# Causal attention block followed by a routed expert feed-forward layer

A Trainium2 kernel in raw Bass, and a series of changes to it. Each change is traced through the code, then its result is given.

The kernel runs in raw engine programs, one per queue, ordered by explicit semaphores. An attention part takes tokens in blocks of `T` = 256: SP loads `x` into the two halves of `xin`, DVE, Pool, PE and ACT normalise, transpose, score, exponentiate and sum in a software pipeline of eight head pairs per block, with two blocks per loop trip. Each finished block is scattered by Pool into the DRAM buffer `rows`, grouped by expert, and pad rows fill the gaps. The feed-forward part then reads `rows` in tiles of 256 tokens through a table of row and expert, and Pool scatters the results to `out`. Single buffers such as `xn` are reused per block, so each overwrite has to be ordered behind the earlier readers by a counted wait.

## The inputs

The reference program's inputs, by name, type and shape:

~~~text
L0_attn_x: float32 [32, 256, 128]
L0_attn_w_kv_down: float32 [128, 128]
L0_attn_w_kv_up: float32 [128, 2048]
L0_attn_w_q: float32 [128, 1024]
L0_attn_w_out: float32 [1024, 128]
L0_ffn_centroids: float32 [8, 128]
L0_ffn_gamma: float32 [8, 128]
L0_ffn_beta: float32 [8, 128]
L0_ffn_W1: float32 [8, 512, 128]
L0_ffn_b1: float32 [8, 512]
L0_ffn_W2: float32 [8, 128, 512]
L0_ffn_b2: float32 [8, 128]
~~~

## The kernel

This version passes the check below. Parts that the changes do not touch are left out, as marked.

~~~python
from contextlib import ExitStack
import concourse.bass as bass
from concourse import mybir
ALU = mybir.AluOpType
ACT = mybir.ActivationFunctionType
AX = mybir.AxisListType
F32 = mybir.dt.float32
F32R = mybir.dt.float32r
BF16 = mybir.dt.bfloat16
U32 = mybir.dt.uint32
I32 = mybir.dt.int32
P = 128
EPS = 1e-5
MASKED = -3.0e38
C_RSTD = 128
C_SHIFT = 129
C_RSTD2 = 130
C_SCORE = 131
C_ID = 132
ROW = 136
NOWHERE = 1 << 20
QCOLS = ((0, P), (P, 3 * P))
def block_kernel(nc, x, wd_t, wup, wq_t, wo, cent_t, gamma_t, beta_t, ffn_w, out):
    ntok, C = x.shape
    T = 256
    NB = ntok // T
    HD = wup.shape[1] // 2
    D = 64
    NH = HD // D
    E = cent_t.shape[1]
    FB = ffn_w.shape[2] // (2 * P)
    PAIRS = NH // 2
    SLOTS = 2 * PAIRS
    ITERS = NB // 2
    PAD = 2 * T
    REGION = ntok + T
    TILES = ntok // T + E - 1
    TILES += -TILES % 8
    assert C == P and PAIRS == 8 and NB % 2 == 0 and ITERS >= 2
    rows = nc.dram_tensor("routed_rows", [E * REGION + T, ROW], F32, kind="Internal").ap()
    with ExitStack() as ctx:
        def sb(name, shape, dt=F32):
            return ctx.enter_context(nc.sbuf_tensor(name, shape, dt))
        def ps(name, shape, dt=F32):
            return ctx.enter_context(nc.psum_tensor(name, shape, dt))
        def sem(name):
            return ctx.enter_context(nc.semaphore(name))
# ... lines 48 to 126 left out
        S = {n: sem(n) for n in names.split()}
        FU = 8
        W1W = FB * P + FB
        WW = W1W + FB * P + 1
# ... lines 131 to 172 left out
        def hinted_loop(eng, first, end):
            return nc.Fori(first, end, engines=bass.OrderedEngineSet([eng.engine]), hint_back_edge=True)
        def ffn_phases(eng, slot):
            for s in range(FU):
                slot(0, 0, s, lambda lag: s >= lag)
            with hinted_loop(eng, 1, TILES // FU) as it:
                m0 = eng.snap(it * FU)
                n0 = eng.snap(it * 16)
                for s in range(FU):
                    slot(m0, n0, s, lambda lag: True)
            for s in range(5):
                slot(TILES, TILES // FU * 16, s, lambda lag: s < lag)
        def pad(eng, experts):
            eng.wait_ge(S["ends_ready"], 1)
            for e in experts:
                row = eng.value_load(ends[0:1, e:e + 1], min_val=0, max_val=(e + 1) * REGION - PAD)
                eng.dma_start(rows[bass.ds(row, PAD), :].rearrange("(t p) c -> p t c", p=P),
                              padr[:]).then_inc(S["pad_stored"], 16)
        def ffn_sp(sp):
            sp.wait_ge(S["table_ready"], 1)
            def slot(m0, n0, s, live):
                if not live(0):
                    return
                if live(FU):
                    sp.wait_ge(stored[s], n0 + n0)
                row = sp.value_load(table[0:1, bass.ds(m0 + s, 1), 0], min_val=0, max_val=E * REGION)
                if s == 0 and not live(FU):
                    sp.wait_ge(S["rows_written"], 16 + 32 * NB)
                    sp.wait_ge(S["pad_stored"], 16 * E)
                sp.dma_start(fin[:, s], rows[bass.ds(row, T), :].rearrange("(t p) c -> p t c", p=P)
                             ).then_inc(f_loaded[s], 16)
            ffn_phases(sp, slot)
        def ffn_pe(pe):
            mm = nc.tensor.matmul
            def slot(m0, n0, s, live):
                if live(1):
                    pe.wait_ge(S["nt_ready"], m0 + s)
                    pe.wait_ge(S["wst_ready"], m0 + s)
                    if live(2):
                        pe.wait_ge(S["relu_a"], m0 + s - 1)
                        pe.wait_ge(S["relu_d"], m0 + s - 1)
                    for j in range(FB):
                        last = mm(psH[:, j, :], wst[:, (s - 1) % 4, j * P:(j + 1) * P], nt[:, (s - 1) % 2, :],
                                  start=True, stop=True)
                    last.then_inc(S["h_done"], 1)
                if live(3):
                    pe.wait_ge(S["yt_ready"], m0 + s - 2)
                    if live(4):
                        pe.wait_ge(S["g_steps"], 2 * (m0 + s - 3))
                    for t in range(2):
                        last = nc.tensor.transpose(psO[:, t, 0:P], yt[:, t * P:(t + 1) * P], ident[:])
                    last.then_inc(S["y_tr"], 1)
                if live(0):
                    pe.wait_ge(S["nn_ready"], m0 + s + 1)
                    if live(1):
                        pe.wait_ge(S["nt_ready"], m0 + s)
                    for t in range(2):
                        last = nc.tensor.transpose(psN[:, t * P:(t + 1) * P], nn[:, t, :], ident[:])
                    last.then_inc(S["n_tr"], 1)
                if live(2):
                    pe.wait_ge(S["relu_a"], m0 + s - 1)
                    pe.wait_ge(S["relu_d"], m0 + s - 1)
                    if live(3):
                        pe.wait_ge(S["yt_ready"], m0 + s - 2)
                    for j in range(FB):
                        a = W1W + j * P
                        last = mm(psY[:, 0, :], wst[:, (s - 2) % 4, a:a + P], hid[:, s % 2, j, :],
                                  start=(j == 0), stop=(j == FB - 1))
                    last.then_inc(S["yt_done"], 1)
# ... lines 242 to 246 left out
            def slot(m0, n0, s, live):
                if live(0):
                    if live(4):
                        act.wait_ge(S["yt_done"], m0 + s - 3)
                        act.wait_ge(S["yt_ready"], m0 + s - 3)
                        act.wait_ge(S["relu_d"], m0 + s - 3)
                    e = act.value_load(table[0:1, bass.ds(m0 + s, 1), 1], min_val=0, max_val=E - 1)
                    nc.scalar.activation(wst[:, s % 4, :], wx[:, bass.ds(e, 1), :].rearrange("p a c -> p (a c)"),
                                         ACT.Copy).then_inc(S["wst_ready"], 1)
                    act.wait_ge(f_loaded[s], n0 + 16)
                    nc.scalar.activation(ea[:, s, :], fin[:, s, :, C_SCORE], ACT.Exp,
                                         scale=-1.0).then_inc(S["exp_done"], 1)
                    act.wait_ge(S["n_tr"], m0 + s + 1)
                    if live(2):
                        act.wait_ge(S["h_done"], m0 + s - 1)
                    nc.scalar.activation(nt[:, s % 2, :], psN[:, 0:T], ACT.Copy).then_inc(S["nt_ready"], 1)
                if live(1):
                    act.wait_ge(S["h_done"], m0 + s)
                    if live(3):
                        act.wait_ge(S["yt_done"], m0 + s - 2)
                    w = wst[:, (s - 1) % 4, :]
                    for j in range(2):
                        last = nc.scalar.activation(hid[:, (s - 1) % 2, j, :], psH[:, j, :], ACT.Relu,
                                                    bias=w[:, FB * P + j:FB * P + j + 1])
                    last.then_inc(S["relu_a"], 1)
                if live(2):
                    act.wait_ge(S["yt_done"], m0 + s - 1)
                    if live(3):
                        act.wait_ge(S["y_tr"], m0 + s - 2)
                    nc.scalar.activation(yt[:], psY[:, 0, :], ACT.Identity,
                                         bias=wst[:, (s - 2) % 4, WW - 1:WW]).then_inc(S["yt_ready"], 1)
            ffn_phases(act, slot)
        def ffn_dve(dve):
            v = nc.vector
            k = [0]
            def link(ins):
                k[0] += 1
                ins.then_inc(S["table_steps"], 1)
                dve.wait_ge(S["table_steps"], k[0])
            dve.wait_ge(S["dest_ready"], NB)
            last_base = base[:, NB % 2, :]
            link(v.tensor_tensor(cnt[:], last_base, regb[:], ALU.subtract))
            link(v.tensor_scalar(cnti[:, 0, :], cnt[:], float(T - 1), None, ALU.add))
            link(v.tensor_single_scalar(cnti[:, 1, :], cnti[:, 0, :], 8, ALU.arith_shift_right))
            link(v.tensor_copy(ntile[:], cnti[:, 1, :]))
            src = ntile[:]
            for n, d in enumerate((1, 2, 4)):
                v.tensor_copy(csum[:, n, 0:d], src[:, 0:d])
                link(v.tensor_tensor(csum[:, n, d:E], src[:, d:E], src[:, 0:E - d], ALU.add))
                src = csum[:, n, :]
            link(v.tensor_tensor(past[:], tix[:].unsqueeze(2).broadcast_to([P, TILES, E]),
                                 src.unsqueeze(1).broadcast_to([P, TILES, E]), ALU.is_ge))
            v.tensor_reduce(texp[:], past[:], AX.X, ALU.add)
            link(v.tensor_tensor(pastn[:], past[:], ntile[:].unsqueeze(1).broadcast_to([P, TILES, E]), ALU.mult))
            link(v.tensor_reduce(tpre[:], pastn[:], AX.X, ALU.add))
            link(v.tensor_tensor(trow[:, 0, :], tix[:], tpre[:], ALU.subtract))
            link(v.tensor_scalar(trow[:, 1, :], trow[:, 0, :], float(T), None, ALU.mult))
            link(v.scalar_tensor_tensor(trow[:, 2, :], texp[:], float(REGION), trow[:, 1, :], ALU.mult, ALU.add))
            v.tensor_scalar(table[:, :, 0], trow[:, 2, :], float(E * REGION), None, ALU.min)
            v.tensor_scalar(table[:, :, 1], texp[:], float(E - 1), None, ALU.min).then_inc(S["table_ready"], 1)
            def slot(m0, n0, s, live):
                if live(0):
                    dve.wait_ge(f_loaded[s], n0 + 16)
                    for t in range(2):
                        last = v.tensor_scalar(ff[:, s, t, :], fin[:, s, t, 0:P], fin[:, s, t, C_RSTD:C_RSTD + 1],
                                               fin[:, s, t, C_SHIFT:C_SHIFT + 1], ALU.mult, ALU.add)
                    last.then_inc(S["ff_done"], 1)
                if live(0):
                    dve.wait_ge(S["ff_done"], m0 + s + 1)
                    if live(1):
                        dve.wait_ge(S["n_tr"], m0 + s)
                    for t in range(2):
                        last = v.tensor_scalar(nn[:, t, :], ff[:, s, t, :], fin[:, s, t, C_RSTD2:C_RSTD2 + 1], None,
                                               ALU.mult)
                    last.then_inc(S["nn_ready"], 1)
                if live(1):
                    dve.wait_ge(S["h_done"], m0 + s)
                    if live(3):
                        dve.wait_ge(S["yt_done"], m0 + s - 2)
                    w = wst[:, (s - 1) % 4, :]
                    for j in range(2, FB):
                        last = v.tensor_scalar(hid[:, (s - 1) % 2, j, :], psH[:, j, :],
                                               w[:, FB * P + j:FB * P + j + 1], 0.0, ALU.add, ALU.max)
                    last.then_inc(S["relu_d"], 1)
                if live(4):
                    b = s % 2
                    dve.wait_ge(S["grs_ready"], m0 + s - 3)
                    if live(5):
                        dve.wait_ge(S["res_ready"], m0 + s - 4)
                    for t in range(2):
                        last = v.tensor_scalar(on[:, t, :], gg[:, b, t, :], gmv[:, b, t, 0:1], grs[:, b, t:t + 1],
                                               ALU.subtract, ALU.mult)
                    last.then_inc(S["on_ready"], 1)
                if live(3):
                    b, sf = (s - 3) % 2, (s - 3) % FU
                    m = m0 + s - 3
                    dve.wait_ge(S["y_tr"], m + 1)
                    for t in range(2):
                        last = v.scalar_tensor_tensor(gg[:, b, t, :], psO[:, t, 0:P], alpha[:, sf, t:t + 1],
                                                      ff[:, sf, t, :], ALU.mult, ALU.add)
                    last.then_inc(S["g_steps"], 1)
                if live(3):
                    dve.wait_ge(S["g_steps"], 2 * m + 1)
                    for t in range(2):
                        last = v.bn_stats(gst[:, t, :], gg[:, b, t, :])
                    last.then_inc(S["g_steps"], 1)
                if live(0):
                    dve.wait_ge(S["exp_done"], m0 + s + 1)
                    v.tensor_scalar(ea1[:], ea[:, s, :], 1.0, None, ALU.add).then_inc(S["alpha_steps"], 1)
                if live(3):
                    dve.wait_ge(S["g_steps"], 2 * m + 2)
                    v.tensor_copy(carry[:], gst[:, 0, 0:1])
                    for t in range(2):
                        last = v.bn_aggr(gmv[:, b, t, :], gst[:, t, :])
                    last.then_inc(S["gmv_ready"], 1)
                if live(0):
                    dve.wait_ge(S["alpha_steps"], m0 + s + 1)
                    v.reciprocal(alpha[:, s, :], ea1[:])
            ffn_phases(dve, slot)
        def ffn_pool(pool):
            g = nc.gpsimd
            def slot(m0, n0, s, live):
                if live(4):
                    m, b, sf = m0 + s - 4, (s - 4) % 2, (s - 4) % FU
                    pool.wait_ge(S["on_ready"], m + 1)
                    if live(6):
                        pool.wait_ge(stored[(s - 6) % FU], n0 + n0 + (32 if s >= 6 else 0))
                    g.tensor_tensor(res[:, b], on[:], fin[:, sf, :, 0:P], ALU.add).then_inc(S["res_ready"], 1)
                if live(3):
                    m3, b3 = m0 + s - 3, (s - 3) % 2
                    pool.wait_ge(S["gmv_ready"], m3 + 1)
                    g.tensor_tensor(gve[:], gmv[:, b3, :, 1], eps_t[:], ALU.add).then_inc(S["gve_done"], 1)
                    pool.wait_ge(S["gve_done"], m3 + 1)
                    g.tensor_tensor(grs[:, b3, :], gve[:], neg_half[:], ALU.pow).then_inc(S["grs_ready"], 1)
                if live(4):
                    wait_apart(pool, S["res_ready"], m + 1)
                    for t in range(2):
                        g.indirect_dma_start(out, bass.IndirectOffsetOnAxis(
                            ap=fin[:, sf, t, C_ID:C_ID + 1].bitcast(U32), axis=0), res[:, b, t, :], None,
                            bounds_check=ntok - 1, oob_is_err=False).then_inc(stored[sf], 16)
# ... lines 387 to 389 left out
        FFN = {"sp": ffn_sp, "pe": ffn_pe, "act": ffn_act, "dve": ffn_dve, "pool": ffn_pool}
        block = ctx.enter_context(nc.Block())
        def wait_apart(eng, what, value):
            if not isinstance(value, int):
                eng.compute_val(value)
            eng.wait_ge(S["x_loaded"], 16)
            eng.wait_ge(what, value)
        AB_SLOTS = HD // P // 2 - 1
        def setup_slot(s, live):
            return s < AB_SLOTS and not live(s + 1)
        def phases(eng, slot):
            for s in range(SLOTS):
                slot(0, 0, s, lambda lag: s >= lag, lambda d: s // PAIRS >= d)
            if ITERS > 2:
                with hinted_loop(eng, 1, ITERS - 1) as it:
                    g0 = eng.snap(it * SLOTS)
                    b0 = eng.snap(it * 2)
                    for s in range(SLOTS):
                        slot(g0, b0, s, lambda lag: True, lambda d: True)
            for s in range(SLOTS):
                slot((ITERS - 1) * SLOTS, NB - 2, s, lambda lag: True,
                     lambda d: s // PAIRS - d < 2)
            for s in range(SLOTS):
                slot(ITERS * SLOTS, NB, s, lambda lag: s < lag, lambda d: s // PAIRS < d)
        @block.sync
        def _(sp):
            for dst_, src in ((wd_s[:], wd_t), (wup_s[:], wup)):
                sp.dma_start(dst_, src).then_inc(S["w_loaded"], 16)
            def load_x(buf, bpar, b, done):
                src = x[bass.ds(b * T, T), :].rearrange("(t p) c -> p t c", p=P)
                sp.dma_start(buf[:, bpar], src).then_inc(done, 16)
            load_x(xin, 0, 0, S["x_loaded"])
            for dst_, src in ((wq_s[:], wq_t), (wo_s[:], wo)):
                sp.dma_start(dst_, src).then_inc(S["qo_loaded"], 16)
            for dst_, src in ((cent[:], cent_t), (gam[:], gamma_t), (bet[:], beta_t),
                              (wx[:, 0:E // 2], ffn_w[:, 0:E // 2]), (wx[:, E // 2:], ffn_w[:, E // 2:])):
                sp.dma_start(dst_, src).then_inc(S["ffnw_loaded"], 16)
            sp.wait_ge(S["x_loaded"], 16)
            load_x(xin, 1, 1, S["x_loaded"])
            def slot(g0, b0, s, live, live_b):
                r, db = s % PAIRS, s // PAIRS
                if r == 0 and live_b(-2):
                    sp.wait_ge(S["xn_ready"], b0 + db + 1)
                    sp.wait_ge(S["x_loaded"], 16 * (b0 + db + 2))
                    load_x(xin, db, b0 + db + 2, S["x_loaded"])
                if r == 3 and live_b(1):
                    if live_b(2):
                        sp.wait_ge(S["x1_ready"], b0 + db - 1)
                    load_x(xres, (db - 1) % 2, b0 + db - 1, S["xr_loaded"])
                if not live(0) and s == 6:
                    pad(sp, range(0, E // 2))
            phases(sp, slot)
            FFN["sp"](sp)
        @block.tensor
        def _(pe):
            mm = nc.tensor.matmul
            pe.wait_ge(S["w_loaded"], 32)
            for j in range(HD // P):
                if j >= 2:
                    pe.wait_ge(S["kv_copied"], j - 1)
                for kv in range(2):
                    last = mm(psS[:, j % 2, kv * P:(kv + 1) * P],
                              wup_s[:, kv * HD + j * P:kv * HD + (j + 1) * P], wd_s[:], start=True, stop=True)
                last.then_inc(S["kv_done"], 1)
            pe.wait_ge(S["qo_loaded"], 32)
            def head_matrices(j):
                pe.wait_ge(S["kv_copied"], j + 1)
                if j >= 2:
                    pe.wait_ge(S["ab_split"], j - 1)
                for e in range(2):
# ... lines 460 to 465 left out
            def turn_x():
                for t in range(2):
                    last = nc.tensor.transpose(psM[:, t * P:(t + 1) * P], xn[:, t, :], ident[:])
                last.then_inc(S["xn_tr"], 1)
            pe.wait_ge(S["consts_ready"], 1)
            pe.wait_ge(S["xn_ready"], 1)
# ... lines 472 to 478 left out
            def scores(q, tb, xb, freed):
                if freed is not None:
                    pe.wait_ge(S["nmax_ready"], freed)
                nk = (q + 1) * P
                for n, (xx, tt) in enumerate(((xt_hi, t_lo), (xt_lo, t_hi), (xt_hi, t_hi))):
                    last = mm(psQ[q], xx[:, xb, q * P:(q + 1) * P], tt[:, tb, :, 0:nk], start=(n == 0), stop=(n == 2))
                last.then_inc(S["s_ready"], 1)
            def slot(g0, b0, s, live, live_b):
# ... lines 487 to 500 left out
                if live(4):
                    pe.wait_ge(S["norm_ready"], g0 + s - 3)
                    if live(5):
                        pe.wait_ge(S["p_split"], g0 + s - 4)
                    for h in range(2):
                        for k in range(3):
                            last = nc.tensor.transpose(psP[:, h, k * P:(k + 1) * P],
                                                       prob[:, s % 4, h, k * P:(k + 1) * P], ident[:])
                    last.then_inc(S["pt_ready"], 1)
                if setup_slot(s, live):
# ... lines 511 to 517 left out
                if live(5):
                    zb, zx = (s - 5) % 2, ((s - 5) // PAIRS) % 2
                    pe.wait_ge(S["p_split"], g0 + s - 4)
                    if (s - 5) % PAIRS == 0:
                        pe.wait_ge(S["xk_split"], b0 + (s - 5) // PAIRS + 1)
                    if live(6):
                        pe.wait_ge(S["z_split"], g0 + s - 5)
                    terms = ((xk_lo, p_hi), (xk_hi, p_lo), (xk_hi, p_hi))
                    for n, (xx, pp) in enumerate(terms):
                        mm(psZ[:, :, :], xx[:, zx, 0, :], pp[:, zb, :, 0:T], start=(n == 0), stop=False,
                           skip_group_check=True)
                    for n, (xx, pp) in enumerate(terms):
                        last = mm(psZ[:, :, P:T], xx[:, zx, 1, :], pp[:, zb, :, T:384], start=False, stop=(n == 2),
                                  skip_group_check=True)
                    last.then_inc(S["z_ready"], 1)
                if live(6):
# ... lines 534 to 537 left out
                    for h in range(2):
                        hh = 2 * ur + h
                        for n, (bb, zz) in enumerate(((ab_lo, z_hi), (ab_hi, z_lo), (ab_hi, z_hi))):
                            last = mm(psU[:, 0:T], bb[:, hh, 1, :], zz[:, ub, h, :],
                                      start=(ur == 0 and h == 0 and n == 0),
# ... lines 543 to 588 left out
        def _(act):
            cp = lambda o, i: nc.scalar.activation(o, i, ACT.Copy)
            for j in range(HD // P):
                act.wait_ge(S["kv_done"], j + 1)
                nc.scalar.activation(kv_t[:, 0, j, :], psS[:, j % 2, 0:P], ACT.Copy, scale=float(D) ** -0.5)
                cp(kv_t[:, 1, j, :], psS[:, j % 2, P:2 * P]).then_inc(S["kv_copied"], 1)
            def matrices_top(j):
                act.wait_ge(S["ab_done"], j + 1)
                cp(ab_hi[:, 2 * j:2 * j + 2].rearrange("p h m c -> p h (m c)"),
                   psAB[j % 2]).then_inc(S["ab_hi_done"], 1)
            matrices_top(0)
            matrices_top(1)
            def xt_top(par):
                cp(xt_hi[:, par, :], psM[:, 0:T]).then_inc(S["xt_hi_done"], 1)
            act.wait_ge(S["xn_tr"], 1)
            xt_top(0)
            def slot(g0, b0, s, live, live_b):
                r, db = s % PAIRS, s // PAIRS
                def exps(q, lag):
                    pb = (s - lag) % 4
                    a, z = QCOLS[q]
                    act.wait_ge(S["nmax_ready"], 2 * (g0 + s - lag) + 1 + q)
                    for h in range(2):
                        last = nc.scalar.activation(prob[:, pb, h, a:z], nscore[:, (s - lag) % 2, h, a:z], ACT.Exp,
                                                    bias=nmax[:, pb, h, q:q + 1], scale=-1.0,
                                                    accum_out=rsum[:, pb, h, q:q + 1])
                    last.then_inc(S["probs_ready"], 1)
                if r == 2 and live_b(-1):
                    act.wait_ge(S["xn_tr"], b0 + db + 2)
                    if live_b(1):
                        act.wait_ge(S["s_ready"], 2 * PAIRS * (b0 + db))
                    xt_top((db + 1) % 2)
                if r == 4 and live_b(2):
                    act.wait_ge(S["f_tr"], b0 + db - 1)
                    cp(ft[:], psM[:, 0:T]).then_inc(S["ft_ready"], 1)
                if r == 6 and live_b(1):
                    act.wait_ge(S["u_done"], PAIRS * (b0 + db))
                    if live_b(2):
                        act.wait_ge(S["a_tr"], b0 + db - 1)
                    cp(at[:], psU[:, 0:T]).then_inc(S["u_copied"], 1)
                if not live(0) and s == 6:
                    pad(act, range(E // 2, E))
                if not live(0) and s == 7:
                    act.wait_ge(S["bias_done"], E // 2 + 1)
                    for e in range(E):
                        last = nc.scalar.activation(wx[:, e, 0:FB * P], wx[:, e, 0:FB * P], ACT.Copy,
                                                    scale=gam[:, e:e + 1])
                    last.then_inc(S["weights_ready"], 1)
                if live(0):
                    act.wait_ge(S["t_ready"], g0 + s + 1)
                    if live(2):
                        act.wait_ge(S["s_ready"], 2 * (g0 + s - 1))
                    cp(t_hi[:, s % 2], psT[:]).then_inc(S["t_hi_done"], 1)
                if live(4):
                    act.wait_ge(S["pt_ready"], g0 + s - 3)
                    if live(6):
                        act.wait_ge(S["z_ready"], g0 + s - 5)
                    cp(p_hi[:, s % 2], psP[:, :, 0:384]).then_inc(S["p_hi_done"], 1)
                if setup_slot(s, live):
                    matrices_top(2 * s + 2)
                    matrices_top(2 * s + 3)
                if live(2):
                    exps(1, 2)
                if live(1):
                    exps(0, 1)
                if live(5):
                    act.wait_ge(S["z_ready"], g0 + s - 4)
                    if live(7):
                        act.wait_ge(S["u_done"], g0 + s - 6)
                    cp(z_hi[:, (s - 5) % 2], psZ[:]).then_inc(S["z_hi_done"], 1)
            phases(act, slot)
            FFN["act"](act)
        @block.vector
        def _(dve):
            v = nc.vector
            def stats(src, st, st_done):
                for t in range(2):
                    last = v.bn_stats(st[:, t, :], src(t))
                last.then_inc(st_done, 1)
            def aggregate(st, mv, st_done, mv_done, n):
                wait_apart(dve, st_done, n)
                for t in range(2):
                    last = v.bn_aggr(mv[:, t, :], st[:, t, :])
                last.then_inc(mv_done, 1)
            def normalise(dst_, src, mv, rs, done):
                for t in range(2):
                    last = v.tensor_scalar(dst_(t), src(t), mv[:, t, 0:1], rs(t), ALU.subtract, ALU.mult)
                last.then_inc(done, 1)
            def prep_stats(par, n):
                dve.wait_ge(S["x_loaded"], 16 * n)
                stats(lambda t: xin[:, par, t, :], st1, S["st1_done"])
            def prep_turned(par, n):
                dve.wait_ge(S["xt_hi_done"], n)
                v.tensor_tensor(xt_lo[:, par, :], psM[:, 0:T], xt_hi[:, par, :].bitcast(F32),
                                ALU.subtract).then_inc(S["x_split"], 1)
# ... lines 684 to 686 left out
            dve.wait_ge(S["rs1_done"], 1)
            normalise(lambda t: xn[:, t, :], lambda t: xin[:, 0, t, :], mv1, lambda t: rs1[:, t:t + 1], S["xn_ready"])
            def matrices_rest(j):
                dve.wait_ge(S["ab_hi_done"], j + 1)
# ... lines 691 to 696 left out
            def slot(g0, b0, s, live, live_b):
                misc_early(g0, b0, s, live, live_b)
                route(b0, s, live_b, 0)
                if live(0):
                    dve.wait_ge(S["t_hi_done"], g0 + s + 1)
                    v.tensor_tensor(t_lo[:, s % 2], psT[:], t_hi[:, s % 2].bitcast(F32),
                                    ALU.subtract).then_inc(S["t_split"], 1)
                route(b0, s, live_b, 1)
                if setup_slot(s, live):
                    matrices_rest(2 * s + 2)
                    matrices_rest(2 * s + 3)
                def score_max(q):
                    p1, n1 = (s - 1) % 4, (s - 1) % 2
                    a, z = QCOLS[q]
                    wait_apart(dve, S["s_ready"], 2 * (g0 + s - 1) + 1 + q)
                    for h in range(2):
                        last = v.tensor_tensor_reduce(nscore[:, n1, h, a:z], psQ[q][:, h, :], mask[:, a:z],
                                                      -1.0, -MASKED, ALU.add, ALU.min, nmax[:, p1, h, q:q + 1])
                    last.then_inc(S["nmax_ready"], 1)
                if live(1):
                    score_max(0)
                route(b0, s, live_b, 2)
                if live(4):
                    dve.wait_ge(S["p_hi_done"], g0 + s - 3)
                    v.tensor_tensor(p_lo[:, s % 2], psP[:, :, 0:384], p_hi[:, s % 2].bitcast(F32),
                                    ALU.subtract).then_inc(S["p_split"], 1)
                route(b0, s, live_b, 3)
                if live(1):
                    score_max(1)
                route(b0, s, live_b, 4)
                if live(2):
                    p2 = (s - 2) % 4
                    dve.wait_ge(S["probs_ready"], 2 * (g0 + s - 1))
                    v.reciprocal(rinv[:, p2].rearrange("p h q -> p (h q)"),
                                 rsum[:, p2].rearrange("p h q -> p (h q)")).then_inc(S["rinv_ready"], 1)
                misc_late(g0, b0, s, live, live_b)
                if live(5):
                    dve.wait_ge(S["z_hi_done"], g0 + s - 4)
                    v.tensor_tensor(z_lo[:, (s - 5) % 2], psZ[:], z_hi[:, (s - 5) % 2].bitcast(F32),
                                    ALU.subtract).then_inc(S["z_split"], 1)
            def route(b0, s, live_b, k):
# ... lines 738 to 744 left out
                if r == 5:
# ... lines 746 to 748 left out
                    elif k == 1:
                        dve.wait_ge(S["argmax_steps"], 3 * n + 1)
                        for t in range(2):
                            last = v.scalar_tensor_tensor(hitr[:, t, :], scv[:, t, :], best[:, t:t + 1], rev_e[:],
                                                          ALU.is_ge, ALU.mult)
                        last.then_inc(S["argmax_steps"], 1)
                    elif k == 2:
# ... lines 756 to 762 left out
                else:
# ... lines 764 to 766 left out
                    if k == 0:
                        dve.wait_ge(S["ranked"], n + 1)
                        v.tensor_tensor(dsv, scv, base[:, db, :].unsqueeze(1).broadcast_to([P, 2, E]), ALU.add)
                        v.tensor_tensor(base[:, 1 - db, :], psM[:, 2 * E:3 * E], base[:, db, :],
                                        ALU.add).then_inc(S["dest_steps"], 1)
                    elif k == 1:
                        dve.wait_ge(S["dest_steps"], 3 * n + 1)
                        v.tensor_tensor(dsel[:], dsv, oh[:], ALU.mult).then_inc(S["dest_steps"], 1)
                    elif k == 2:
                        dve.wait_ge(S["dest_steps"], 3 * n + 2)
# ... lines 777 to 780 left out
            def misc_early(g0, b0, s, live, live_b):
# ... lines 782 to 794 left out
                if r == 4 and live_b(2):
                    n = b0 + db - 1
                    dve.wait_ge(S["r3_steps"], 6 * n - 4)
                    v.scalar_tensor_tensor(pay[:, db, :, C_SHIFT], mv3[:, :, 0], -1.0, pay[:, db, :, C_RSTD],
                                           ALU.mult, ALU.mult)
                    v.tensor_copy(pay[:, db, :, C_ID].bitcast(U32), idf[:, db, :])
                    v.tensor_scalar(idf[:, 1 - db, :], idf[:, db, :], float(T), None, ALU.add)
# ... lines 802 to 826 left out
        def _(pool):
            g = nc.gpsimd
            def inv_sqrt(dst_, ve, src, mv_done, ve_done, done, n):
                pool.wait_ge(mv_done, n)
                g.tensor_tensor(ve[:], src, eps_t[:], ALU.add).then_inc(ve_done, 1)
                pool.wait_ge(ve_done, n)
                g.tensor_tensor(dst_, ve[:], neg_half[:], ALU.pow).then_inc(done, 1)
            def prep_split(par, n):
                wait_apart(pool, S["xn_ready"], n)
                g.tensor_copy(xk_hi[:, par], xn[:]).then_inc(S["xk_hi_done"], 1)
                pool.wait_ge(S["xk_hi_done"], n)
                g.tensor_tensor(xk_lo[:, par], xn[:], xk_hi[:, par].bitcast(F32),
                                ALU.subtract).then_inc(S["xk_split"], 1)
            steps = ctx.enter_context(nc.semaphore("const_steps"))
            nst = [0]
            def step(ins):
                nst[0] += 1
                ins.then_inc(steps, 1)
                pool.wait_ge(steps, nst[0])
            step(g.memset(neg_half[:], -0.5))
            step(g.memset(eps_t[:], EPS))
            inv_sqrt(rs1[:], ve1, mv1[:, :, 1], S["mv1_done"], S["ve1_done"], S["rs1_done"], 1)
            step(g.memset(ident[:], 0.0))
            step(g.affine_select(ident[:], ident[:], [[-1, P]], ALU.not_equal, 1.0, base=0, channel_multiplier=1))
            step(g.memset(onesb[:], 1.0))
            step(g.memset(mask[:], 0.0))
            for a in (0, T):
                step(g.affine_select(mask[:, a:a + P], mask[:, a:a + P], [[-1, P]], ALU.is_ge, MASKED, base=0,
                                     channel_multiplier=1))
            step(g.affine_select(before[:], onesb[:], [[1, P]], ALU.is_gt, 0.0, base=0, channel_multiplier=-1))
            step(g.iota(iota_i[:], [[-1, E]], base=E, channel_multiplier=0))
            step(g.tensor_copy(rev_e[:], iota_i[:]))
            step(g.iota(iota_i[:], [[REGION, E]], base=0, channel_multiplier=0))
            step(g.tensor_copy(base[:, 0, :], iota_i[:]))
            step(g.tensor_copy(regb[:], iota_i[:]))
            step(g.iota(tixi[:], [[1, TILES]], base=0, channel_multiplier=0))
            step(g.tensor_copy(tix[:], tixi[:]))
            step(g.memset(padr[:], 0.0))
            g.memset(padr[:, :, C_ID:C_ID + 1].bitcast(U32), NOWHERE).then_inc(S["pads_ready"], 1)
            step(g.iota(iota_i[:, 0:2], [[P, 2]], base=0, channel_multiplier=1))
            g.tensor_copy(idf[:, 0, :], iota_i[:, 0:2]).then_inc(S["consts_ready"], 1)
            pool.wait_ge(S["pads_ready"], 1)
            pool.dma_start(rows[E * REGION:E * REGION + T, :].rearrange("(t p) c -> p t c", p=P),
                           padr[:, 0:2]).then_inc(S["rows_written"], 16)
            prep_split(0, 1)
            def normalise(dst_, src, mv, rs, done):
                for t in range(2):
                    last = g.tensor_scalar(dst_(t), src(t), mv[:, t, 0:1], rs(t), ALU.subtract, ALU.mult)
                last.then_inc(done, 1)
            def prep_rstd(n):
                inv_sqrt(rs1[:], ve1, mv1[:, :, 1], S["mv1_done"], S["ve1_done"], S["rs1_done"], n)
            def prep_norm(par, n):
                wait_apart(pool, S["rs1_done"], n)
                pool.wait_ge(S["xk_split"], n - 1)
                normalise(lambda t: xn[:, t, :], lambda t: xin[:, par, t, :], mv1,
                          lambda t: rs1[:, t:t + 1], S["xn_ready"])
            def slot(g0, b0, s, live, live_b):
                r, db = s % PAIRS, s // PAIRS
                if r == 0 and not live(s + 1) and not live_b(1):
                    prep_rstd(2)
                    prep_norm(1, 2)
                if live(2):
                    p2 = (s - 2) % 4
                    pool.wait_ge(S["rinv_ready"], g0 + s - 1)
                    for q, (a, z) in enumerate(((0, P), (P, 384))):
                        pr = prob[:, p2, :, a:z]
                        last = g.tensor_tensor(pr, pr, rinv[:, p2, :, q:q + 1].broadcast_to([P, 2, z - a]), ALU.mult)
                    last.then_inc(S["norm_ready"], 1)
                if r == 0 and live_b(2):
                    inv_sqrt(rs2[:], ve2, mv2[:, :, 1], S["mv2_done"], S["ve2_done"], S["rs2_done"], b0 + db - 1)
                if r == 1 and live_b(2):
                    n = b0 + db - 1
                    pool.wait_ge(S["a_norm"], n)
                    pool.wait_ge(S["xr_loaded"], 16 * n)
                    g.tensor_tensor(pay[:, db, :, 0:P], an[:], xres[:, db], ALU.add).then_inc(S["x1_ready"], 1)
                k = [6 * (b0 + db - 2) + (0 if r == 2 else 2)]
                def link(ins):
                    k[0] = k[0] + 1
                    ins.then_inc(S["r3_steps"], 1)
                    pool.wait_ge(S["r3_steps"], k[0])
                rs3 = pay[:, db, :, C_RSTD]
                if r == 2 and live_b(2):
                    n = b0 + db - 2
                    pool.wait_ge(S["mv3_done"], n + 1)
                    link(g.tensor_tensor(ve3[:], mv3[:, :, 1], eps_t[:], ALU.add))
                    g.tensor_tensor(rs3, ve3[:], neg_half[:], ALU.pow).then_inc(S["r3_steps"], 1)
                    wait_apart(pool, S["r3_steps"], 6 * n + 2)
                    normalise(lambda t: fn[:, t, :], lambda t: pay[:, db, t, 0:P], mv3,
                              lambda t: pay[:, db, t, C_RSTD:C_RSTD + 1], S["f_ready"])
                if r == 3 and live_b(2):
                    pool.wait_ge(S["rows_written"], 16 + 32 * (b0 + db - 2))
                    link(g.tensor_tensor(w3[:, 0, :], mv3[:, :, 1], rs3, ALU.mult))
                    link(g.tensor_tensor(w3[:, 1, :], w3[:, 0, :], rs3, ALU.mult))
                    link(g.tensor_tensor(w3[:, 2, :], w3[:, 1, :], eps_t[:], ALU.add))
                    link(g.tensor_tensor(pay[:, db, :, C_RSTD2], w3[:, 2, :], neg_half[:], ALU.pow))
                if r == 4 and live_b(-2):
                    prep_rstd(b0 + db + 3)
                if r == 5 and live_b(-1):
                    if live_b(1):
                        wait_apart(pool, S["z_ready"], PAIRS * (b0 + db))
                    prep_split((db + 1) % 2, b0 + db + 2)
                if r == 6 and live_b(-2):
                    prep_norm(db, b0 + db + 3)
                if r == 7 and live_b(2):
                    if not live(0) and db == 1:
                        pool.wait_ge(S["pad_stored"], 16 * E)
                    wait_apart(pool, S["dest_ready"], b0 + db - 1)
                    for t in range(2):
                        g.indirect_dma_start(rows, bass.IndirectOffsetOnAxis(ap=dst[:, db, t:t + 1], axis=0),
                                             pay[:, db, t, :], None).then_inc(S["rows_written"], 16)
            phases(pool, slot)
            FFN["pool"](pool)
def kernel(L0_attn_x, L0_attn_w_kv_down, L0_attn_w_kv_up, L0_attn_w_q, L0_attn_w_out, L0_ffn_centroids,
           L0_ffn_gamma, L0_ffn_beta, L0_ffn_W1, L0_ffn_b1, L0_ffn_W2, L0_ffn_b2):
    import numpy as np
    import concourse.bacc as bacc
    from concourse.bass_utils import run_bass_kernel_spmd
    shape = L0_attn_x.shape
    C = shape[-1]
    HD = L0_attn_w_q.shape[1]
    E, F, _ = L0_ffn_W1.shape
    lay = lambda a, *perm: np.ascontiguousarray(np.transpose(a, perm))
    arrays = {
        "x": np.asarray(L0_attn_x).reshape(-1, C),
        "wd_t": lay(L0_attn_w_kv_down, 1, 0),
        "wup": np.asarray(L0_attn_w_kv_up),
        "wq_t": lay(np.asarray(L0_attn_w_q).reshape(C, HD // P, P), 2, 1, 0),
        "wo": lay(np.asarray(L0_attn_w_out).reshape(HD // P, P, C), 1, 0, 2),
        "cent_t": lay(L0_ffn_centroids, 1, 0),
# ... lines 956 to 965 left out
    args = [nc.dram_tensor(k, a.shape, mybir.dt.from_np(a.dtype), kind="ExternalInput").ap()
            for k, a in arrays.items()]
    out = nc.dram_tensor("out", arrays["x"].shape, F32, kind="ExternalOutput").ap()
# ... lines 969 to 972 left out
~~~

## The check

Each version is built for the chip and then run in the instruction-level simulator with its race detector on. The run must end, and the outputs must be finite and agree with the reference within bounds. A version can fail by a data race (a PSUM bank conflict among them), a semaphore race, a deadlock, NaN or inf, wrong values, a read of memory that it has not written, or a refusal by the build. The simulator fills memory that was never written with NaN and refuses most reads of bytes that still belong to an earlier tile.

## Change 1, to the kernel above

~~~diff
--- before.py
+++ after.py
@@ -424,13 +424,10 @@
             for dst_, src in ((cent[:], cent_t), (gam[:], gamma_t), (bet[:], beta_t),
                               (wx[:, 0:E // 2], ffn_w[:, 0:E // 2]), (wx[:, E // 2:], ffn_w[:, E // 2:])):
                 sp.dma_start(dst_, src).then_inc(S["ffnw_loaded"], 16)
-            sp.wait_ge(S["x_loaded"], 16)
-            load_x(xin, 1, 1, S["x_loaded"])
             def slot(g0, b0, s, live, live_b):
                 r, db = s % PAIRS, s // PAIRS
                 if r == 0 and live_b(-2):
                     sp.wait_ge(S["xn_ready"], b0 + db + 1)
-                    sp.wait_ge(S["x_loaded"], 16 * (b0 + db + 2))
                     load_x(xin, db, b0 + db + 2, S["x_loaded"])
                 if r == 3 and live_b(1):
                     if live_b(2):
@@ -438,6 +435,9 @@
                     load_x(xres, (db - 1) % 2, b0 + db - 1, S["xr_loaded"])
                 if not live(0) and s == 6:
                     pad(sp, range(0, E // 2))
+            sp.wait_ge(S["pads_ready"], 1)
+            sp.dma_start(rows[E * REGION:E * REGION + T, :].rearrange("(t p) c -> p t c", p=P),
+                         padr[:, 0:2]).then_inc(S["rows_written"], 16)
             phases(sp, slot)
             FFN["sp"](sp)
         @block.tensor
@@ -877,6 +877,7 @@
                 inv_sqrt(rs1[:], ve1, mv1[:, :, 1], S["mv1_done"], S["ve1_done"], S["rs1_done"], n)
             def prep_norm(par, n):
                 wait_apart(pool, S["rs1_done"], n)
+                pool.wait_ge(S["xn_tr"], n - 1)
                 pool.wait_ge(S["xk_split"], n - 1)
                 normalise(lambda t: xn[:, t, :], lambda t: xin[:, par, t, :], mv1,
                           lambda t: rs1[:, t:t + 1], S["xn_ready"])
~~~

The change drops the prologue load of block 1 and two SP waits on `x_loaded`, adds a tail store of `rows` on SP beside Pool's own, and makes `prep_norm` wait on `xn_tr`. Two things are to be checked: whether every `rows_written` threshold still covers the stores it stands for, and whether block 1 reaches `xin[:, 1]` before the statistics that `x_loaded` releases.

`rows[E * REGION:E * REGION + T, :]` is now stored from `padr[:, 0:2]` by SP ahead of `phases(sp, slot)` and by Pool ahead of `prep_split(0, 1)`. Neither store waits for the other; each stands behind a wait for `pads_ready` at 1. The Trainium skill's page "DMA: Bandwidth & Descriptors" says that only a waited completion semaphore orders two DMAs, so these writes of the same bytes are a data race. The bytes are equal, so the overlap alone would not spoil DRAM on a chip. The count does suffer: `ffn_sp` waits for `16 + 32 * NB`, while 32 + 32 * NB now arrive, so 16 can be outstanding.

Block 1 is a second fault. The slots load `b0 + db + 2`, so block 2 brings `x_loaded` to 32, which `prep_stats` takes for n = 2. `xin[:, 1]` is first written by block 3, behind `xn_ready` at 2, which `prep_norm(1, 2)` raises after reading `xin[:, 1]`. The double store is met first: the load of block 2 that releases those statistics stands behind SP's store and has still to land, while Pool's store is two small instructions behind `pads_ready`.

Verdict: it fails with a data race.

Result: the version failed with a data race.

~~~text
RaceCondition: Single-core race (core 0)
WRITE(routed_rows) without proper synchronization with prior op WRITE(routed_rows) that updates rows_written to 16, but this WRITE only waited on rows_written >= 0. Both are SDMA packets (numbered per (queue, engine) ring, over the whole run, in the order their producers registered them): prior is packets on HWDGE queue of SP (qSPDynamicHW) engines 0,1,2,3,4,5,6,7,8,9,10,11,12,13,14,15 (#10 on engine 0); current is packets on SWDGE queue 0 (qPoolDynamic) engines 0,1,2,3,4,5,6,7,8,9,10,11,12,13,14,15 (#0 on engine 0): different DMA queues, and nothing but a waited semaphore orders packets acros [cut]
[cut]
~~~

## Change 2, to the kernel above

~~~diff
--- before.py
+++ after.py
@@ -419,18 +419,16 @@
                 src = x[bass.ds(b * T, T), :].rearrange("(t p) c -> p t c", p=P)
                 sp.dma_start(buf[:, bpar], src).then_inc(done, 16)
             load_x(xin, 0, 0, S["x_loaded"])
+            load_x(xin, 1, 1, S["x_loaded"])
             for dst_, src in ((wq_s[:], wq_t), (wo_s[:], wo)):
                 sp.dma_start(dst_, src).then_inc(S["qo_loaded"], 16)
             for dst_, src in ((cent[:], cent_t), (gam[:], gamma_t), (bet[:], beta_t),
                               (wx[:, 0:E // 2], ffn_w[:, 0:E // 2]), (wx[:, E // 2:], ffn_w[:, E // 2:])):
                 sp.dma_start(dst_, src).then_inc(S["ffnw_loaded"], 16)
-            sp.wait_ge(S["x_loaded"], 16)
-            load_x(xin, 1, 1, S["x_loaded"])
             def slot(g0, b0, s, live, live_b):
                 r, db = s % PAIRS, s // PAIRS
                 if r == 0 and live_b(-2):
                     sp.wait_ge(S["xn_ready"], b0 + db + 1)
-                    sp.wait_ge(S["x_loaded"], 16 * (b0 + db + 2))
                     load_x(xin, db, b0 + db + 2, S["x_loaded"])
                 if r == 3 and live_b(1):
                     if live_b(2):
@@ -438,6 +436,9 @@
                     load_x(xres, (db - 1) % 2, b0 + db - 1, S["xr_loaded"])
                 if not live(0) and s == 6:
                     pad(sp, range(0, E // 2))
+            sp.wait_ge(S["pads_ready"], 1)
+            sp.dma_start(rows[E * REGION:E * REGION + T, :].rearrange("(t p) c -> p t c", p=P),
+                         padr[:, 0:2]).then_inc(S["rows_written"], 16)
             phases(sp, slot)
             FFN["sp"](sp)
         @block.tensor
@@ -865,9 +866,6 @@
             g.memset(padr[:, :, C_ID:C_ID + 1].bitcast(U32), NOWHERE).then_inc(S["pads_ready"], 1)
             step(g.iota(iota_i[:, 0:2], [[P, 2]], base=0, channel_multiplier=1))
             g.tensor_copy(idf[:, 0, :], iota_i[:, 0:2]).then_inc(S["consts_ready"], 1)
-            pool.wait_ge(S["pads_ready"], 1)
-            pool.dma_start(rows[E * REGION:E * REGION + T, :].rearrange("(t p) c -> p t c", p=P),
-                           padr[:, 0:2]).then_inc(S["rows_written"], 16)
             prep_split(0, 1)
             def normalise(dst_, src, mv, rs, done):
                 for t in range(2):
@@ -877,7 +875,6 @@
                 inv_sqrt(rs1[:], ve1, mv1[:, :, 1], S["mv1_done"], S["ve1_done"], S["rs1_done"], n)
             def prep_norm(par, n):
                 wait_apart(pool, S["rs1_done"], n)
-                pool.wait_ge(S["xk_split"], n - 1)
                 normalise(lambda t: xn[:, t, :], lambda t: xin[:, par, t, :], mv1,
                           lambda t: rs1[:, t:t + 1], S["xn_ready"])
             def slot(g0, b0, s, live, live_b):
@@ -909,8 +906,7 @@
                     n = b0 + db - 2
                     pool.wait_ge(S["mv3_done"], n + 1)
                     link(g.tensor_tensor(ve3[:], mv3[:, :, 1], eps_t[:], ALU.add))
-                    g.tensor_tensor(rs3, ve3[:], neg_half[:], ALU.pow).then_inc(S["r3_steps"], 1)
-                    wait_apart(pool, S["r3_steps"], 6 * n + 2)
+                    link(g.tensor_tensor(rs3, ve3[:], neg_half[:], ALU.pow))
                     normalise(lambda t: fn[:, t, :], lambda t: pay[:, db, t, 0:P], mv3,
                               lambda t: pay[:, db, t, C_RSTD:C_RSTD + 1], S["f_ready"])
                 if r == 3 and live_b(2):
~~~

The change issues both first `x` loads together, drops SP's `x_loaded` waits, moves the tail store to SP, drops `prep_norm`'s `xk_split` wait and uses `link` for `rs3`. Two things are to be checked: whether each `x_loaded` threshold proves that the block it stands for has landed, and whether every read of `xn` is ordered before `prep_norm` overwrites it.

Each `load_x` fills 128 partitions and adds its 16 to `x_loaded` as one increment from each of 16 DMA engines. Blocks 0 and 1 are now issued back to back on that semaphore. For block 0, `dve.wait_ge(S["x_loaded"], 16 * n)` in `prep_stats` asks for 16. Eight engines that have finished both loads also make 16, with eight shares of block 0 missing. The Trainium skill's page "DMA: Bandwidth & Descriptors" describes this hazard for two DMAs in flight on one semaphore. The wait no longer proves block 0, which is a semaphore race.

`xn` holds a second fault. `prep_split(1, 2)` in slot 5 reads it for `xk_lo` and raises `xk_split`. `prep_norm(0, 3)` in slot 6 overwrites it after `rs1_done` at 3, which `prep_rstd(3)` raised in slot 4, before that read was issued. The read is therefore uncovered. The `x_loaded` fault is met first, because block 0's statistics precede every slot.

Verdict: it fails with a semaphore race.

Result: the version failed with a semaphore race.

~~~text
SemaphoreRace: DVE (I-4811) waits for semaphore $112 x_loaded >= 16, which can be met by SP (I-54) (incremented it to 16) and also by SP (I-55) (incremented it to 32): on hardware the wait may pass after either.
~~~

## Change 3, to the kernel above

~~~diff
--- before.py
+++ after.py
@@ -909,8 +909,7 @@
                     n = b0 + db - 2
                     pool.wait_ge(S["mv3_done"], n + 1)
                     link(g.tensor_tensor(ve3[:], mv3[:, :, 1], eps_t[:], ALU.add))
-                    g.tensor_tensor(rs3, ve3[:], neg_half[:], ALU.pow).then_inc(S["r3_steps"], 1)
-                    wait_apart(pool, S["r3_steps"], 6 * n + 2)
+                    link(g.tensor_tensor(rs3, ve3[:], neg_half[:], ALU.pow))
                     normalise(lambda t: fn[:, t, :], lambda t: pay[:, db, t, 0:P], mv3,
                               lambda t: pay[:, db, t, C_RSTD:C_RSTD + 1], S["f_ready"])
                 if r == 3 and live_b(2):
~~~

The change issues the `pow` that writes `rs3` through `link`, in place of an explicit increment followed by `wait_apart` on `r3_steps`. Two things are to be checked: whether the count that `link` waits for equals the `r3_steps` value after that `pow`, and whether `normalise` still needs nothing from the `compute_val` call or the `x_loaded` wait inside `wait_apart`.

`k` starts at `6 * (b0 + db - 2)` when `r == 2`, and `n` there is `b0 + db - 2`. The `link` on `ve3` raises `r3_steps` and waits for 6n + 1. The `link` on `rs3` raises it once more and waits for 6n + 2, the value that the explicit wait named. The `pow` still adds exactly one, so DVE's `6 * n - 4`, with its own n of `b0 + db - 1`, is that same number. The four links at `r == 3` start from it and end at 6n + 6, where the next block begins. The count holds.

`normalise` reads `pay[:, db, t, 0:P]`, `mv3` and the column `C_RSTD`. The column is covered by the wait behind the `pow`, and `mv3` by `mv3_done` at `n + 1`. `xin` is no operand here, and Pool already passed `x_loaded` at 16 inside `prep_split(0, 1)`. `compute_val` receives only the threshold, and `link` hands `k[0]` straight to `pool.wait_ge`, as the `ve3` step already does. Both places hold.

Verdict: it passes the check.

Result: the version passed the check.

## Change 4, to the kernel above

~~~diff
--- before.py
+++ after.py
@@ -419,6 +419,7 @@
                 src = x[bass.ds(b * T, T), :].rearrange("(t p) c -> p t c", p=P)
                 sp.dma_start(buf[:, bpar], src).then_inc(done, 16)
             load_x(xin, 0, 0, S["x_loaded"])
+            load_x(xin, 1, 1, S["x_loaded"])
             for dst_, src in ((wq_s[:], wq_t), (wo_s[:], wo)):
                 sp.dma_start(dst_, src).then_inc(S["qo_loaded"], 16)
             for dst_, src in ((cent[:], cent_t), (gam[:], gamma_t), (bet[:], beta_t),
~~~

The change adds a load of block 1 into `xin[:, 1]` right after the load of block 0 and keeps the later load of that block. Two things are to be checked: whether all writes and reads of `xin[:, 1]` are ordered against one another, and whether each wait for `x_loaded` at a multiple of 16 proves that the block it stands for has landed.

SP now issues `load_x(xin, 1, 1, S["x_loaded"])` twice: right behind block 0, and again behind `sp.wait_ge(S["x_loaded"], 16)`. Both write `xin[:, 1]`. A count of 16 does not show that the first of them has landed, and statistics released at 32 may read `xin[:, 1]` while the second still writes. The bytes are equal, but the writes and reads are not ordered.

Each load raises `x_loaded` by 16 through engines that finish independently. At SP's wait for 16, blocks 0 and 1 are both in flight, so 16 may be sixteen engines done with block 0, or eight engines done with both blocks. The value no longer stands for block 0, and that is a semaphore race. It is met before the first fault, because the second load of block 1 is issued only behind this wait.

The later thresholds are also 16 short. `prep_stats` with n = 3 takes 48 for block 2, yet blocks 0, 1 and 1 alone supply 48.

Verdict: it fails with a semaphore race.

Result: the version failed with a semaphore race.

~~~text
SemaphoreRace: SP (I-64) waits for semaphore $112 x_loaded >= 16, which can be met by SP (I-54) (incremented it to 16) and also by SP (I-55) (incremented it to 32): on hardware the wait may pass after either.
~~~

## Change 5, to the kernel above

~~~diff
--- before.py
+++ after.py
@@ -604,11 +604,10 @@
             xt_top(0)
             def slot(g0, b0, s, live, live_b):
                 r, db = s % PAIRS, s // PAIRS
-                def exps(q, lag):
+                def exps(h, lag):
                     pb = (s - lag) % 4
-                    a, z = QCOLS[q]
-                    act.wait_ge(S["nmax_ready"], 2 * (g0 + s - lag) + 1 + q)
-                    for h in range(2):
+                    act.wait_ge(S["nmax_ready"], 2 * (g0 + s - lag) + 1 + h)
+                    for q, (a, z) in enumerate(QCOLS):
                         last = nc.scalar.activation(prob[:, pb, h, a:z], nscore[:, (s - lag) % 2, h, a:z], ACT.Exp,
                                                     bias=nmax[:, pb, h, q:q + 1], scale=-1.0,
                                                     accum_out=rsum[:, pb, h, q:q + 1])
@@ -645,8 +644,8 @@
                         act.wait_ge(S["z_ready"], g0 + s - 5)
                     cp(p_hi[:, s % 2], psP[:, :, 0:384]).then_inc(S["p_hi_done"], 1)
                 if setup_slot(s, live):
-                    matrices_top(2 * s + 2)
-                    matrices_top(2 * s + 3)
+                    matrices_top(2 * s)
+                    matrices_top(2 * s + 1)
                 if live(2):
                     exps(1, 2)
                 if live(1):
~~~

The change makes each `exps` call handle one head over both column ranges instead of one range over both heads, and lowers the `matrices_top` indices in setup slots by two. Two things are to be checked: whether the `nmax_ready` wait covers every `nscore` and `nmax` range the call reads, and whether `matrices_top` fills each `ab_hi` pair that `matrices_rest` waits for.

`score_max(q)` writes the columns `QCOLS[q]` of both heads and raises `nmax_ready` once, so pair p stands at 2p + 1 after columns 0:128 and at 2p + 2 after 128:384. `exps(0, 1)` waits for the first of these and now reads head 0 over both ranges. Its columns 128:384 and its `nmax` entry for q = 1 are uncovered. This fault begins in slot 1, where `live(1)` does.

Slot 0 meets the other place earlier. With 16 heads `HD // P` is 8 and `AB_SLOTS` is 3. ACT's prologue fills `ab_hi[:, 0:4]`, and slot 0 now calls `matrices_top(0)` and `matrices_top(1)` again, raising `ab_hi_done` to 3 and 4. On DVE `matrices_rest(2)` waits for `j + 1` = 3, which the rewrite of pair 0 supplies, while `ab_hi[:, 4:6]` is unwritten.

Slots 1 and 2 reach only pair 5, so heads 12 to 15 stay empty, although PE reads `bb[:, hh, 1, :]` head by head. The kernel reads `ab_hi` memory that it has not written.

Verdict: it reads memory that it has not written, or goes out of bounds.

Result: the version read memory that it had not written, or went out of bounds.

~~~text
RuntimeError: Attempt to read data for sbuf tensor ab_hi (id: 6) accessed memory that's uninitialized
~~~

## Change 6, on top of change 3

~~~diff
--- before.py
+++ after.py
@@ -877,6 +877,7 @@
                 inv_sqrt(rs1[:], ve1, mv1[:, :, 1], S["mv1_done"], S["ve1_done"], S["rs1_done"], n)
             def prep_norm(par, n):
                 wait_apart(pool, S["rs1_done"], n)
+                pool.wait_ge(S["xn_tr"], n - 1)
                 pool.wait_ge(S["xk_split"], n - 1)
                 normalise(lambda t: xn[:, t, :], lambda t: xin[:, par, t, :], mv1,
                           lambda t: rs1[:, t:t + 1], S["xn_ready"])
~~~

The change adds a Pool wait in `prep_norm` for `xn_tr` to reach `n - 1`, before the existing `xk_split` wait. Two things are to be checked: whether PE can reach that `turn_x` without anything Pool issues after this wait, and whether `n - 1` counts the transposes that read the `xn` about to be overwritten, at both calls of `prep_norm`.

In slot 0 `prep_norm(1, 2)` waits for `xn_tr` at 1. PE's earlier waits, `w_loaded`, `kv_copied` and `qo_loaded`, rest on SP and ACT. The waits printed right below the definition of `turn_x` are `consts_ready` at 1, raised by Pool's `idf` copy, and `xn_ready` at 1, raised by DVE behind `rs1_done` at 1 from Pool's first `inv_sqrt`. Both Pool steps stand in its prologue, ahead of the new wait.

At `r == 6` Pool first passes `pool.wait_ge(S["rinv_ready"], g0 + s - 1)`. DVE raises that behind `probs_ready` at `2 * (g0 + s - 1)`, which ACT reaches with `exps(1, 2)` of the same slot, four slots after `act.wait_ge(S["xn_tr"], b0 + db + 2)`. The count is therefore already there, and no circle can close.

`prep_norm(par, n)` replaces the `xn` of the (n - 1)th block. `turn_x` raises `xn_tr` once, on the second of two transposes, and PE completes matmuls in program order, so `n - 1` covers both reads. That is 1 in slot 0 and `b0 + db + 2` at `prep_norm(db, b0 + db + 3)`, the number that ACT also uses. Both calls count correctly.

Verdict: it passes the check.

Result: the version passed the check.

## Change 7, to the kernel above

~~~diff
--- before.py
+++ after.py
@@ -877,6 +877,7 @@
                 inv_sqrt(rs1[:], ve1, mv1[:, :, 1], S["mv1_done"], S["ve1_done"], S["rs1_done"], n)
             def prep_norm(par, n):
                 wait_apart(pool, S["rs1_done"], n)
+                pool.wait_ge(S["xn_tr"], n - 1)
                 pool.wait_ge(S["xk_split"], n - 1)
                 normalise(lambda t: xn[:, t, :], lambda t: xin[:, par, t, :], mv1,
                           lambda t: rs1[:, t:t + 1], S["xn_ready"])
~~~

The change makes `prep_norm` on Pool wait for `xn_tr` at `n - 1` between its `rs1_done` and `xk_split` waits. Two things are to be checked: whether `n - 1` matches the number of `turn_x` calls due before `xn` is rewritten, in the first slot and in the loop, and whether no `turn_x` counted there depends on Pool work placed after the wait.

`xn_tr` rises by one per `turn_x`, on its second transpose, and PE completes its transposes in program order. The n-th filling of `xn` raises `xn_ready` to n, so before it is written the earlier n - 1 fillings must have been turned. `prep_norm(1, 2)` in slot 0 asks for 1, the count that ACT awaits before `xt_top(0)`. In the loop `prep_norm(db, b0 + db + 3)` asks for `b0 + db + 2`, the count that ACT awaits at `r == 2` of that block. The numbers match.

The first `turn_x` needs `consts_ready` at 1 and `xn_ready` at 1. They rest on Pool's `idf` copy and on Pool's first `inv_sqrt`, both issued in the prologue before the new wait. In the loop, slot `r == 6` begins with Pool's wait for `rinv_ready` at `g0 + s - 1`. That needs `probs_ready` at `2 * (g0 + s - 1)`, hence ACT's `exps(1, 2)` of this slot, and ACT issues it after passing `xn_tr` at `b0 + db + 2` in slot `r == 2`. Pool thus waits for a count already reached.

Verdict: it passes the check.

Result: the version passed the check.
